# A change to a kernel

A Trainium2 kernel in raw Bass. Each change is traced through the code before it is run; then its result is given, and at the end why.

## The inputs

From the reference program:

~~~python
kernel_name = 'mk_adj_resnorm_d1_adj_r2_9a4e15'
_drawn_inputs = setup_inputs
def setup_inputs(seed: int=0):
    np.random.seed(seed)
    _w = jnp.asarray
    def _rec_inputs():
        import jax
        import jax.numpy as jnp
        _gk = jax.random.key(seed)
        x = 7.22e-05 + 1 * jax.random.normal(jax.random.fold_in(_gk, 1), (128, 128, 512), jnp.float32)
        _a = jax.random.bernoulli(jax.random.fold_in(_gk, 2), 0.03125, (128, 128, 128))
        _a = jnp.logical_or(_a, jnp.eye(128, dtype=bool))
        adj = _a.astype(jnp.int32)
        return (x, adj)
    x, adj = _rec_inputs()
    def _L0_gnn_setup():
        import jax, jax.numpy as jnp
        import numpy as np
        import math
        D_MODEL = 512
        N_HEADS = 16
        D_HEAD = D_MODEL // N_HEADS
        B, S = (4, 1024)
        key = jax.random.key(seed)
        ks = jax.random.split(key, 10)
        x = jax.random.normal(ks[0], (B, S, D_MODEL), dtype=jnp.float32)
        mask = jax.random.randint(ks[1], (B, S, S), 0, 2, dtype=jnp.int32)
        eye = jnp.eye(S, dtype=jnp.int32)[None]
        mask = jnp.maximum(mask, eye)
        std = 1.0 / math.sqrt(D_MODEL)
        Wq = jax.random.normal(ks[2], (D_MODEL, D_MODEL), dtype=jnp.float32) * std
        Wk = jax.random.normal(ks[3], (D_MODEL, D_MODEL), dtype=jnp.float32) * std
        Wv = jax.random.normal(ks[4], (D_MODEL, D_MODEL), dtype=jnp.float32) * std
        Wo = jax.random.normal(ks[5], (D_MODEL, D_MODEL), dtype=jnp.float32) * std
        bq = jnp.zeros((D_MODEL,), dtype=jnp.float32)
        bk = jnp.zeros((D_MODEL,), dtype=jnp.float32)
        bv = jnp.zeros((D_MODEL,), dtype=jnp.float32)
        bo = jnp.zeros((D_MODEL,), dtype=jnp.float32)
        return {'x': x, 'mask': mask, 'Wq': Wq, 'bq': bq, 'Wk': Wk, 'bk': bk, 'Wv': Wv, 'bv': bv, 'Wo': Wo, 'bo': bo}
    _L0_gnn_all = _L0_gnn_setup()
    _L0_gnn_in = {k: v for k, v in _L0_gnn_all.items() if k in ('Wq', 'bq', 'Wk', 'bk', 'Wv', 'bv', 'Wo', 'bo')}
    del _L0_gnn_all
    return {'x': x, 'adj': adj, 'L0_gnn_Wq': _L0_gnn_in['Wq'], 'L0_gnn_bq': _L0_gnn_in['bq'], 'L0_gnn_Wk': _L0_gnn_in['Wk'], 'L0_gnn_bk': _L0_gnn_in['bk'], 'L0_gnn_Wv': _L0_gnn_in['Wv'], 'L0_gnn_bv': _L0_gnn_in['bv'], 'L0_gnn_Wo': _L0_gnn_in['Wo'], 'L0_gnn_bo': _L0_gnn_in['bo']}
def setup_inputs(seed=0):
    import zlib
    import numpy as np
    out = dict(_drawn_inputs(seed))
    spreads = {'L0_gnn_bq': (0.0, 0.1),
     'L0_gnn_bk': (0.0, 0.1),
     'L0_gnn_bv': (0.0, 0.1),
     'L0_gnn_bo': (0.0, 0.1)}
    factors = {}
    for name, (base, spread) in spreads.items():
        noise = np.random.default_rng([zlib.crc32(name.encode()), seed]).standard_normal(out[name].shape)
        drawn = base * np.exp(spread * noise) if base else spread * noise
        out[name] = jnp.asarray(drawn.astype(out[name].dtype))
    for name, factor in factors.items():
        out[name] = (out[name] * factor).astype(out[name].dtype)
    return out
~~~

## The kernel

This version passes the check below.

~~~python
from contextlib import ExitStack
import concourse.bass as bass
from concourse import mybir
ALU = mybir.AluOpType
ACT = mybir.ActivationFunctionType
F32 = mybir.dt.float32
F32R = mybir.dt.float32r
I32 = mybir.dt.int32
AX_X = mybir.AxisListType.X
P = 128
GB = 4
ROUND = 8
DH = 32
MASKED = -3.0e38
EPS = 1e-5
def gnn_attention(nc, x, adj, Wq, bq, Wk, bk, Wv, bv, Wo, bo, out):
    NB, S, D = x.shape
    KC = D // P
    H = D // DH
    HC = H // KC
    TOK = GB * S
    SCALE = float(DH) ** -0.5
    assert S == P and KC == GB == HC == 4 and NB % ROUND == 0
    FIRST, LAST = -ROUND, NB + 1
    BODY = 3
    ROUNDS = (NB - ROUND - BODY) // ROUND
    TAIL = BODY + ROUND * ROUNDS
    with ExitStack() as ctx:
        def sb(name, shape, dt=F32):
            return ctx.enter_context(nc.sbuf_tensor(name, shape, dt))
        def bank(name, shape):
            return ctx.enter_context(nc.psum_tensor(name, shape, F32))
        def sem(name):
            return ctx.enter_context(nc.semaphore(name))
        w_hi = [sb(f"w{w}_hi", [P, KC, D], F32R) for w in "kqvo"]
        w_lo = [sb(f"w{w}_lo", [P, KC, D], F32R) for w in "kqvo"]
        x_in = sb("x_in", [P, 2, TOK])
        xT_raw = sb("xT_raw", [P, TOK])
        xT_hi = [sb(f"xT_hi{i}", [P, KC, TOK], F32R) for i in range(2)]
        xT_lo = [sb(f"xT_lo{i}", [P, KC, TOK], F32R) for i in range(2)]
        qT = [sb(f"qT{i}", [P, KC, TOK]) for i in range(2)]
        q_hi = sb("q_hi", [P, KC, S], F32R)
        q_lo = sb("q_lo", [P, KC, S], F32R)
        k_blocks_hi = sb("k_blocks_hi", [P, KC, HC * S], F32R)
        k_blocks_lo = sb("k_blocks_lo", [P, KC, HC * S], F32R)
        kT = [sb(f"kT{i}", [P, KC, TOK]) for i in range(2)]
        v = sb("v", [P, ROUND, D])
        probs = [sb(f"probs{i}", [P, H, S]) for i in range(2)]
        probsT = sb("probsT", [P, 2 * HC, S])
        oT_hi = sb("oT_hi", [P, KC, S], F32R)
        oT_lo = sb("oT_lo", [P, KC, S], F32R)
        rows = sb("rows", [P, 2, D])
        adj_in = sb("adj_in", [P, 4, S], I32)
        mask_add = sb("mask_add", [P, 2, S])
        ident = sb("ident", [P, P])
        bq_col = sb("bq_col", [P, KC])
        bq_scaled = sb("bq_scaled", [P, KC])
        bk_col = sb("bk_col", [P, KC])
        bv_all = sb("bv_all", [P, D])
        bo_all = sb("bo_all", [P, D])
        neg_max = sb("neg_max", [P, 2, H])
        exp_sum = sb("exp_sum", [P, 2, H])
        inv_sum = sb("inv_sum", [P, 2, H])
        moments = sb("moments", [P, 2, 6])
        mean_var = sb("mean_var", [P, 2, 2])
        var_eps = sb("var_eps", [P, 2])
        rstd = sb("rstd", [P, 2])
        minus_half = sb("minus_half", [P, 1])
        eps = sb("eps", [P, 1])
        scores = bank("scores", [P, KC, HC * S])
        pT_bank = [bank(f"pT_bank{i}", [P, HC * S]) for i in range(2)]
        bank_a = bank("bank_a", [P, D])
        bank_b = bank("bank_b", [P, D])
        w_loaded = [None] + [sem(f"w{w}_loaded") for w in "qvo"]
        wk_loaded = [sem(f"wk_loaded{i}") for i in range(KC)]
        bqk_loaded, bv_loaded, bo_loaded = sem("bqk_loaded"), sem("bv_loaded"), sem("bo_loaded")
        x_loaded = [sem(f"x_loaded{i}") for i in range(2)]
        x_first_loaded = [sem(f"x_first_loaded{i}") for i in range(2)]
        adj_loaded = [sem(f"adj_loaded{i}") for i in range(4)]
        rows_loaded = [sem(f"rows_loaded{i}") for i in range(2)]
        rows_stored = [sem(f"rows_stored{i}") for i in range(2)]
        cleared = sem("cleared")
        ident_ready = sem("ident_ready")
        wk_hi_ready, wk_lo_ready = sem("wk_hi_ready"), sem("wk_lo_ready")
        w_hi_ready, w_lo_ready = sem("w_hi_ready"), sem("w_lo_ready")
        bq_ready = sem("bq_ready")
        xT_done, xT_hi_ready, xT_lo_ready = sem("xT_done"), sem("xT_hi_ready"), sem("xT_lo_ready")
        q_done, q_ready = sem("q_done"), sem("q_ready")
        k_done, k_ready = sem("k_done"), sem("k_ready")
        v_done, v_ready = sem("v_done"), sem("v_ready")
        q_hi_ready, q_lo_ready, mask_ready = sem("q_hi_ready"), sem("q_lo_ready"), sem("mask_ready")
        o_hi_ready, o_lo_ready = sem("o_hi_ready"), sem("o_lo_ready")
        y_done, y_added, bo_added = sem("y_done"), sem("y_added"), sem("bo_added")
        moments_ready, mean_ready = sem("moments_ready"), sem("mean_ready")
        var_ready, rstd_ready, normed = sem("var_ready"), sem("rstd_ready"), sem("normed")
        k_hi_ready, k_lo_ready = sem("k_hi_ready"), sem("k_lo_ready")
        scores_done, masked = sem("scores_done"), sem("masked")
        max_ready, exp_ready = sem("max_ready"), sem("exp_ready")
        inv_ready, probs_ready = sem("inv_ready"), sem("probs_ready")
        pT_done, pT_ready, o_done = sem("pT_done"), sem("pT_ready"), sem("o_done")
        class Step:
            def __init__(self, n, u):
                self.n, self.u = n, u
                self.peeled = isinstance(n, int)
            def has(self, ahead):
                return not self.peeled or 0 <= ROUND * self.n + self.u + ahead < NB
            def slot(self, ahead, slots):
                return (self.u + ahead) % slots
            def group(self, ahead):
                return (self.u + ahead) // GB % 2
            def tokens(self, ahead):
                return slice((self.u + ahead) % GB * P, ((self.u + ahead) % GB + 1) * P)
            def fills(self, ahead, slots):
                return (ROUND // slots) * self.n + (self.u + ahead) // slots + 1
            def batch(self, ahead):
                return ROUND * self.n + (self.u + ahead)
        def wait(eng, semaphore, step, ahead, per=1, more=0):
            if step.peeled:
                upto = per * step.batch(ahead) + (more if per > 1 else 1)
                upto = min(upto, per * NB)
                if upto > 0:
                    eng.wait_ge(semaphore, upto)
            else:
                eng.wait_ge(semaphore, per * ROUND * step.n + (per * (step.u + ahead) + (more if per > 1 else 1)))
        def run(eng, do_step):
            for s in range(FIRST, BODY):
                do_step(Step(s // ROUND, s % ROUND))
            with eng.Fori(0, ROUNDS) as n:
                for u in range(BODY, BODY + ROUND):
                    do_step(Step(n, u))
            for s in range(TAIL, LAST + 1):
                do_step(Step(s // ROUND, s % ROUND))
        block = ctx.enter_context(nc.Block())
        @block.sync
        def _(sp):
            staging = [probs[0][:], probs[1][:], v[:, :GB, :], v[:, GB:, :]]
            def load_x(batch, c, dst, loaded):
                blocks = x[bass.ds(batch, GB)].rearrange("b (k t) (c q f) -> c q t (b k) f", t=DH, q=HC, f=DH)
                for q in range(HC):
                    sp.dma_start(dst[DH * q:DH * (q + 1), :].rearrange("t (b f) -> t b f", f=DH),
                                 blocks[c, q]).then_inc(loaded, 16)
            def load_weight(w, dram):
                flat = staging[w].rearrange("p a b -> p (a b)").rearrange("p (c n) -> p c n", c=KC)
                sp.dma_start(flat, dram.rearrange("(c p) n -> p c n", p=P)).then_inc(w_loaded[w], 16)
            for c in range(KC):
                load_x(0, c, x_in[:, c, :] if c < 2 else rows[:, c - 2, :],
                       x_loaded[c] if c < 2 else x_first_loaded[c - 2])
                sp.dma_start(staging[0].rearrange("p a b -> p (a b)")[:, c * D:(c + 1) * D],
                             Wk[c * P:(c + 1) * P, :]).then_inc(wk_loaded[c], 16)
            sp.dma_start(bk_col[:], bk.rearrange("(c p) -> p c", p=P),
                         allow_slow_non_contiguous=True).then_inc(bqk_loaded, 16)
            sp.dma_start(bq_col[:], bq.rearrange("(c p) -> p c", p=P),
                         allow_slow_non_contiguous=True).then_inc(bqk_loaded, 16)
            load_weight(1, Wq)
            def step(st):
                u = st.u
                if st.has(-1):
                    slot = st.slot(-1, 2)
                    if st.peeled and st.batch(-1) < 2:
                        wait(sp, xT_done, st, 3)
                    else:
                        sp.wait_ge(rows_stored[slot], 16 * (st.fills(-1, 2) - 1))
                    sp.dma_start(rows[:, slot, :],
                                 x[bass.ds(st.batch(-1), 1)].rearrange("b t d -> t (b d)")
                                 ).then_inc(rows_loaded[slot], 16)
                c = (u + 2) % KC
                if st.has(10 - c) and not (st.peeled and st.batch(0) < FIRST + 2):
                    wait(sp, xT_done, st, 8)
                    load_x(st.batch(10 - c), c, x_in[:, c % 2, :], x_loaded[c % 2])
                if st.peeled and st.batch(0) == FIRST + 2:
                    load_weight(2, Wv)
                    sp.dma_start(bv_all[:], bv.partition_broadcast(P)).then_inc(bv_loaded, 16)
                if st.peeled and st.batch(0) == FIRST + 3:
                    load_weight(3, Wo)
                    sp.dma_start(bo_all[:], bo.partition_broadcast(P)).then_inc(bo_loaded, 16)
                if st.has(4):
                    slot = st.slot(4, 4)
                    wait(sp, mask_ready, st, 0)
                    sp.dma_start(adj_in[:, slot, :], adj[bass.ds(st.batch(4), 1)].rearrange("b q k -> q (b k)")
                                 ).then_inc(adj_loaded[slot], 16)
                if st.has(-2):
                    slot = st.slot(-2, 2)
                    wait(sp, normed, st, -2)
                    sp.dma_start(out[bass.ds(st.batch(-2), 1)].rearrange("b t d -> t (b d)"),
                                 rows[:, slot, :]).then_inc(rows_stored[slot], 16)
            run(sp, step)
            for slot in range(2):
                sp.wait_ge(rows_stored[slot], 16 * (NB // 2))
        @block.gpsimd
        def _(pool):
            nc.gpsimd.memset(ident[:], 0.0).then_inc(cleared, 1)
            nc.gpsimd.memset(minus_half[:], -0.5).then_inc(cleared, 1)
            nc.gpsimd.memset(eps[:], EPS).then_inc(cleared, 1)
            pool.wait_ge(cleared, 3)
            nc.gpsimd.affine_select(out=ident[:], in_=ident[:], compare_op=ALU.not_equal, fill=1.0, base=0,
                                    pattern=[[-1, P]], channel_multiplier=1).then_inc(ident_ready, 1)
            nc.gpsimd.memset(k_blocks_hi[:].bitcast(F32), 0.0).then_inc(cleared, 1)
            nc.gpsimd.memset(k_blocks_lo[:].bitcast(F32), 0.0).then_inc(cleared, 1)
            pool.wait_ge(cleared, 5)
            def k_low(st, j):
                rows_j, keys_j = slice(DH * j, DH * (j + 1)), slice(j * S, (j + 1) * S)
                wait(pool, k_lo_ready, st, 1, per=4, more=j)
                wait(pool, k_hi_ready, st, 1, per=4, more=j + 1)
                nc.gpsimd.tensor_tensor(k_blocks_lo[rows_j, :, keys_j], kT[st.group(1)][rows_j, :, st.tokens(1)],
                                        k_blocks_hi[rows_j, :, keys_j].bitcast(F32),
                                        ALU.subtract).then_inc(k_lo_ready, 1)
            def step(st):
                wait(pool, k_lo_ready, st, 0, per=4, more=4)
                if st.has(1):
                    pool.wait_ge(adj_loaded[st.slot(1, 4)], 16 * st.fills(1, 4))
                    wait(pool, masked, st, -1, per=4, more=4)
                if st.has(-2):
                    slot = st.slot(-2, 2)
                    if st.peeled and st.batch(-2) == 0:
                        pool.wait_ge(bo_loaded, 16)
                    pool.wait_ge(rows_loaded[slot], 16 * st.fills(-2, 2))
                    nc.gpsimd.tensor_tensor(rows[:, slot, :], rows[:, slot, :], bo_all[:],
                                            ALU.add).then_inc(bo_added, 1)
                if st.has(1):
                    nc.gpsimd.tensor_scalar(mask_add[:, st.slot(1, 2), :],
                                            adj_in[:, st.slot(1, 4), :],
                                            0.0, MASKED, ALU.is_equal, ALU.mult).then_inc(mask_ready, 1)
                if st.has(1):
                    wait(pool, mask_ready, st, 1)
                    wait(pool, bo_added, st, -2)
                    k_low(st, 0)
                    k_low(st, 1)
                if st.has(-2):
                    two = st.slot(-2, 2)
                    wait(pool, k_lo_ready, st, 1, per=4, more=2)
                    wait(pool, mean_ready, st, -2)
                    nc.gpsimd.tensor_tensor(var_eps[:, two:two + 1], mean_var[:, two, 1:2], eps[:],
                                            ALU.add).then_inc(var_ready, 1)
                    wait(pool, var_ready, st, -2)
                    nc.gpsimd.tensor_tensor(rstd[:, two:two + 1], var_eps[:, two:two + 1], minus_half[:],
                                            ALU.pow).then_inc(rstd_ready, 1)
                if st.has(1):
                    wait(pool, rstd_ready, st, -2)
                    k_low(st, 2)
                    k_low(st, 3)
            run(pool, step)
        @block.scalar
        def _(act):
            staging = [probs[0][:], probs[1][:], v[:, :GB, :], v[:, GB:, :]]
            def wk_hi(c):
                act.wait_ge(wk_loaded[c], 16)
                nc.scalar.activation(w_hi[0][:, c, :], staging[0].rearrange("p a b -> p (a b)")[:, c * D:(c + 1) * D],
                                     ACT.Copy).then_inc(wk_hi_ready, 1)
            def weight_hi(w):
                act.wait_ge(w_loaded[w], 16)
                nc.scalar.activation(w_hi[w][:].rearrange("p c n -> p (c n)"),
                                     staging[w].rearrange("p a b -> p (a b)"),
                                     ACT.Copy).then_inc(w_hi_ready, 1)
            def exps(st, ahead, c):
                two = st.slot(ahead, 2)
                wait(act, max_ready, st, ahead, per=4, more=c + 1)
                for h in range(HC * c, HC * (c + 1)):
                    last = nc.scalar.activation(probs[two][:, h, :], probs[two][:, h, :], ACT.Exp,
                                                bias=neg_max[:, two, h:h + 1],
                                                accum_out=exp_sum[:, two, h:h + 1])
                last.then_inc(exp_ready, 1)
            def k_high(st, heads):
                for j in heads:
                    rows_j = slice(DH * j, DH * (j + 1))
                    nc.scalar.activation(k_blocks_hi[rows_j, :, j * S:(j + 1) * S],
                                         kT[st.group(1)][rows_j, :, st.tokens(1)],
                                         ACT.Copy).then_inc(k_hi_ready, 1)
            def probsT_out(st, c):
                wait(act, pT_done, st, -1, per=4, more=c + 1)
                if c >= 2:
                    wait(act, o_done, st, -1, per=4, more=c - 1)
                nc.scalar.activation(probsT[:, c % 2 * HC:(c % 2 + 1) * HC, :].rearrange("p h q -> p (h q)"),
                                     pT_bank[c % 2][:], ACT.Copy).then_inc(pT_ready, 1)
            def step(st):
                chunk = st.u % GB
                if st.has(-2):
                    wait(act, o_done, st, -2, per=4, more=4)
                    nc.scalar.activation(oT_hi[:].rearrange("p c q -> p (c q)"), bank_a[:],
                                         ACT.Copy).then_inc(o_hi_ready, 1)
                if st.has(-1):
                    if not st.has(3):
                        exps(st, -1, 2)
                    exps(st, -1, 3)
                if st.has(8):
                    if chunk == 0:
                        wait(act, v_done, st, 3)
                    wait(act, xT_done, st, 8)
                    nc.scalar.activation(xT_hi[st.group(8)][:, chunk, :], xT_raw[:],
                                         ACT.Copy).then_inc(xT_hi_ready, 1)
                if st.peeled and st.batch(0) < -GB:
                    wk_hi(chunk)
                if st.peeled and st.batch(0) == -GB - 1:
                    weight_hi(1)
                if st.peeled and st.batch(0) == -GB:
                    act.wait_ge(bqk_loaded, 32)
                    act.wait_ge(bq_ready, 1)
                if st.has(-1) and not st.has(4):
                    for c in range(KC):
                        probsT_out(st, c)
                if st.has(0):
                    exps(st, 0, 0)
                if st.has(4):
                    wait(act, k_done, st, 4)
                    nc.scalar.activation(kT[st.group(4)][:, chunk, :], bank_a[:], ACT.Identity,
                                         bias=bk_col[:, chunk:chunk + 1]).then_inc(k_ready, 1)
                if st.peeled and st.batch(0) == -GB:
                    weight_hi(2)
                if st.peeled and st.batch(0) == -GB + 1:
                    weight_hi(3)
                if st.has(1):
                    if st.peeled and st.batch(0) == -1:
                        act.wait_ge(cleared, 5)
                    wait(act, k_ready, st, 4)
                    wait(act, scores_done, st, 0, per=4, more=4)
                    k_high(st, (0, 1))
                if st.has(0):
                    exps(st, 0, 1)
                if st.has(1):
                    k_high(st, (2, 3))
                if st.has(-1) and st.has(4):
                    probsT_out(st, 0)
                    probsT_out(st, 1)
                if st.has(4):
                    wait(act, q_done, st, 4)
                    nc.scalar.activation(qT[st.group(4)][:, chunk, :], bank_b[:], ACT.Identity,
                                         bias=bq_scaled[:, chunk:chunk + 1], scale=SCALE).then_inc(q_ready, 1)
                if st.has(1):
                    wait(act, q_ready, st, 4)
                    nc.scalar.activation(q_hi[:], qT[st.group(1)][:, :, st.tokens(1)],
                                         ACT.Copy).then_inc(q_hi_ready, 1)
                if st.has(-1) and st.has(4):
                    probsT_out(st, 2)
                    probsT_out(st, 3)
                if st.has(0) and st.has(4):
                    exps(st, 0, 2)
            run(act, step)
        @block.vector
        def _(dve):
            staging = [probs[0][:], probs[1][:], v[:, :GB, :], v[:, GB:, :]]
            def wk_lo(c):
                dve.wait_ge(wk_hi_ready, c + 1)
                nc.vector.tensor_tensor(w_lo[0][:, c, :], staging[0].rearrange("p a b -> p (a b)")[:, c * D:(c + 1) * D],
                                        w_hi[0][:, c, :].bitcast(F32), ALU.subtract).then_inc(wk_lo_ready, 1)
            def weight_lo(w):
                dve.wait_ge(w_hi_ready, w)
                nc.vector.tensor_tensor(w_lo[w][:].rearrange("p c n -> p (c n)"),
                                        staging[w].rearrange("p a b -> p (a b)"),
                                        w_hi[w][:].bitcast(F32).rearrange("p c n -> p (c n)"),
                                        ALU.subtract).then_inc(w_lo_ready, 1)
            def masked_scores(st, c):
                two = st.slot(0, 2)
                wait(dve, scores_done, st, 0, per=4, more=c + 1)
                nc.vector.tensor_tensor(probs[two][:, HC * c:HC * (c + 1), :],
                                        scores[:, c, :].rearrange("p (j k) -> p j k", j=HC),
                                        mask_add[:, two, :].unsqueeze(1).broadcast_to([P, HC, S]),
                                        ALU.add).then_inc(masked, 1)
            def maxima(st, c):
                two = st.slot(0, 2)
                wait(dve, masked, st, 0, per=4, more=c + 1)
                nc.vector.tensor_reduce(neg_max[:, two, HC * c:HC * (c + 1)],
                                        probs[two][:, HC * c:HC * (c + 1), :], axis=AX_X, op=ALU.max,
                                        negate=True).then_inc(max_ready, 1)
            def normalise(st, ahead, c):
                two = st.slot(ahead, 2)
                heads = slice(HC * c, HC * (c + 1))
                wait(dve, exp_ready, st, ahead, per=4, more=c + 1)
                nc.vector.reciprocal(inv_sum[:, two, heads], exp_sum[:, two, heads]).then_inc(inv_ready, 1)
                wait(dve, inv_ready, st, ahead, per=4, more=c + 1)
                nc.vector.tensor_tensor(probs[two][:, heads, :], probs[two][:, heads, :],
                                        inv_sum[:, two, heads].unsqueeze(2).broadcast_to([P, HC, S]),
                                        ALU.mult).then_inc(probs_ready, 1)
            def step(st):
                chunk, two = st.u % GB, st.slot(0, 2)
                slot = half = st.slot(-2, 2)
                if st.has(-2):
                    wait(dve, o_hi_ready, st, -2)
                    nc.vector.tensor_tensor(oT_lo[:].rearrange("p c q -> p (c q)"), bank_a[:],
                                            oT_hi[:].bitcast(F32).rearrange("p c q -> p (c q)"),
                                            ALU.subtract).then_inc(o_lo_ready, 1)
                if st.has(8):
                    src = x_in[:, chunk % 2, :]
                    if st.peeled and st.batch(8) in (2, 3):
                        src = rows[:, chunk - 2, :]
                        dve.wait_ge(x_first_loaded[chunk - 2], 16 * HC)
                    elif st.peeled and st.batch(8) < 2:
                        dve.wait_ge(x_loaded[chunk], 16 * HC)
                    else:
                        dve.wait_ge(x_loaded[chunk % 2], 16 * HC * (st.fills(8, 2) - 1))
                    wait(dve, xT_lo_ready, st, 7)
                    nc.vector.transpose(xT_raw[:], src).then_inc(xT_done, 1)
                if st.has(0):
                    wait(dve, mask_ready, st, 0)
                    masked_scores(st, 0)
                    masked_scores(st, 1)
                    maxima(st, 0)
                    maxima(st, 1)
                    masked_scores(st, 2)
                    masked_scores(st, 3)
                if st.has(-1):
                    normalise(st, -1, 2)
                    normalise(st, -1, 3)
                if st.has(0):
                    maxima(st, 2)
                if st.has(-2):
                    wait(dve, y_done, st, -2)
                    wait(dve, bo_added, st, -2)
                    nc.vector.tensor_tensor(rows[:, slot, :], bank_b[:], rows[:, slot, :],
                                            ALU.add).then_inc(y_added, 1)
                    wait(dve, y_added, st, -2)
                    nc.vector.bn_stats(moments[:, half, :], rows[:, slot, :]).then_inc(moments_ready, 1)
                if st.has(-2):
                    wait(dve, moments_ready, st, -2)
                if st.has(0):
                    maxima(st, 3)
                if st.has(-2):
                    nc.vector.bn_aggr(mean_var[:, half, :], moments[:, half, :]).then_inc(mean_ready, 1)
                if st.has(8):
                    wait(dve, xT_hi_ready, st, 8)
                    nc.vector.tensor_tensor(xT_lo[st.group(8)][:, chunk, :],
                                            xT_raw[:],
                                            xT_hi[st.group(8)][:, chunk, :].bitcast(F32),
                                            ALU.subtract).then_inc(xT_lo_ready, 1)
                if st.peeled and st.batch(0) < -GB:
                    wk_lo(chunk)
                if st.peeled and st.batch(0) == -GB - 1:
                    dve.wait_ge(bqk_loaded, 32)
                    nc.vector.tensor_scalar(bq_scaled[:], bq_col[:], SCALE, None, ALU.mult).then_inc(bq_ready, 1)
                    weight_lo(1)
                if st.peeled and st.batch(0) == -GB:
                    weight_lo(2)
                    dve.wait_ge(bv_loaded, 16)
                if st.peeled and st.batch(0) == -GB + 1:
                    weight_lo(3)
                if st.has(0):
                    normalise(st, 0, 0)
                    normalise(st, 0, 1)
                if st.has(-2):
                    wait(dve, rstd_ready, st, -2)
                    nc.vector.tensor_scalar(rows[:, slot, :], rows[:, slot, :], mean_var[:, half, 0:1],
                                            rstd[:, half:half + 1], ALU.subtract, ALU.mult).then_inc(normed, 1)
                if st.has(1):
                    wait(dve, q_hi_ready, st, 1)
                    nc.vector.tensor_tensor(q_lo[:], qT[st.group(1)][:, :, st.tokens(1)], q_hi[:].bitcast(F32),
                                            ALU.subtract).then_inc(q_lo_ready, 1)
                if st.has(4):
                    wait(dve, v_done, st, 4)
                    nc.vector.tensor_tensor(v[:, st.slot(4, ROUND), :], bank_b[:], bv_all[:],
                                            ALU.add).then_inc(v_ready, 1)
            run(dve, step)
        @block.tensor
        def _(pe):
            pe.wait_ge(ident_ready, 1)
            def three_passes(dst, left, right, before_chunk=lambda c: None):
                for c in range(KC):
                    before_chunk(c)
                    for a, b in ((0, 0), (0, 1), (1, 0)):
                        last = nc.tensor.matmul(dst, left[a](c), right[b](c), start=(c == 0 and a == b),
                                                stop=(c == KC - 1 and a == 1))
                return last
            def scores_of(st, c):
                wait(pe, masked, st, -1, per=4, more=c + 1)
                nc.tensor.matmul(scores[:, c, :], q_hi[:, c, :], k_blocks_hi[:, c, :], start=True, stop=False)
                nc.tensor.matmul(scores[:, c, :], q_hi[:, c, :], k_blocks_lo[:, c, :], start=False, stop=False)
                nc.tensor.matmul(scores[:, c, :], q_lo[:, c, :], k_blocks_hi[:, c, :], start=False,
                                 stop=True).then_inc(scores_done, 1)
            def probs_transposed(st, c):
                two = st.slot(-1, 2)
                wait(pe, probs_ready, st, -1, per=4, more=c + 1)
                wait(pe, pT_ready, st, -1, per=4, more=c - 1)
                for j in range(HC):
                    last = nc.tensor.transpose(pT_bank[c % 2][:, j * S:(j + 1) * S],
                                               probs[two][:, HC * c + j, :], ident[:])
                last.then_inc(pT_done, 1)
            def attention_out(st, c):
                wait(pe, pT_ready, st, -1, per=4, more=c + 1)
                for j in range(HC):
                    h = HC * c + j
                    last = nc.tensor.matmul(bank_a[DH * j:DH * (j + 1), c * S:(c + 1) * S],
                                            v[:, st.slot(-1, ROUND), DH * h:DH * (h + 1)],
                                            probsT[:, c % 2 * HC + j, :], start=True, stop=True,
                                            tile_position=(0, DH * j))
                last.then_inc(o_done, 1)
            def step(st):
                chunk = st.u % GB
                cols = st.tokens(0)
                g = st.group(4)
                if st.has(0):
                    wait(pe, k_lo_ready, st, 0, per=4, more=4)
                    wait(pe, q_lo_ready, st, 0)
                    for c in range(KC):
                        scores_of(st, c)
                if st.has(4):
                    first = st.peeled and st.batch(4) == 0
                    if chunk == 0 and not first:
                        wait(pe, xT_lo_ready, st, 7)
                    if st.has(-2):
                        wait(pe, o_lo_ready, st, -2)
                    else:
                        wait(pe, k_ready, st, 3)
                    def chunk_ready(c):
                        if first:
                            pe.wait_ge(xT_lo_ready, c + 1)
                            pe.wait_ge(wk_lo_ready, c + 1)
                    three_passes(bank_a[:], [lambda c: w_hi[0][:, c, cols], lambda c: w_lo[0][:, c, cols]],
                                 [lambda c: xT_hi[g][:, c, :], lambda c: xT_lo[g][:, c, :]],
                                 chunk_ready).then_inc(k_done, 1)
                if st.has(-2):
                    if st.peeled and st.batch(-2) == 0:
                        pe.wait_ge(w_lo_ready, 3)
                    wait(pe, o_lo_ready, st, -2)
                    wait(pe, v_ready, st, 3)
                    wait(pe, y_added, st, -3)
                    three_passes(bank_b[:], [lambda c: oT_hi[:, c, :], lambda c: oT_lo[:, c, :]],
                                 [lambda c: w_hi[3][:, c, :], lambda c: w_lo[3][:, c, :]]).then_inc(y_done, 1)
                if st.has(-1):
                    probs_transposed(st, 0)
                    probs_transposed(st, 1)
                if st.has(4):
                    if st.peeled and st.batch(4) == 0:
                        pe.wait_ge(w_lo_ready, 1)
                    wait(pe, y_added, st, -2)
                    wait(pe, v_ready, st, 3)
                    three_passes(bank_b[:], [lambda c: w_hi[1][:, c, cols], lambda c: w_lo[1][:, c, cols]],
                                 [lambda c: xT_hi[g][:, c, :], lambda c: xT_lo[g][:, c, :]]).then_inc(q_done, 1)
                if st.has(-1):
                    wait(pe, k_ready, st, 4)
                    wait(pe, o_lo_ready, st, -2)
                    wait(pe, v_ready, st, -1)
                    attention_out(st, 0)
                    attention_out(st, 1)
                    probs_transposed(st, 2)
                    probs_transposed(st, 3)
                if st.has(4):
                    wait(pe, q_ready, st, 4)
                    if st.peeled and st.batch(4) == 0:
                        pe.wait_ge(w_lo_ready, 2)
                    three_passes(bank_b[:], [lambda c: xT_hi[g][:, c, cols], lambda c: xT_lo[g][:, c, cols]],
                                 [lambda c: w_hi[2][:, c, :], lambda c: w_lo[2][:, c, :]]).then_inc(v_done, 1)
                if st.has(-1):
                    attention_out(st, 2)
                    attention_out(st, 3)
            run(pe, step)
_INS = ['x', 'adj', 'L0_gnn_Wq', 'L0_gnn_bq', 'L0_gnn_Wk', 'L0_gnn_bk', 'L0_gnn_Wv', 'L0_gnn_bv',
        'L0_gnn_Wo', 'L0_gnn_bo']
def kernel(**inputs):
    import numpy as _np
    import concourse.bacc as _bacc
    from concourse import mybir as _mybir
    from concourse.bass_utils import run_bass_kernel_spmd as _run
    nc = _bacc.Bacc("TRN2", target_bir_lowering=False, num_devices=1)
    arrays, args = {}, []
    for name in _INS:
        a = _np.ascontiguousarray(inputs[name])
        arrays[f"in_{name}_dram"] = a
        args.append(nc.dram_tensor(f"in_{name}_dram", a.shape, _mybir.dt.from_np(a.dtype), kind="ExternalInput").ap())
    shape = arrays["in_x_dram"].shape
    args.append(nc.dram_tensor("out_dram", shape, _mybir.dt.float32, kind="ExternalOutput").ap())
    gnn_attention(nc, *args)
    r = _run(nc, [arrays], core_ids=[0])
    return r.results[0]["out_dram"]
~~~

## The check

Each version is built for the chip and then run in the instruction-level simulator with its race detector on. The run must end, and the outputs must be finite and agree with the reference within bounds. A version can fail by a data race, a semaphore race, a deadlock, NaN or inf, wrong values, a read of memory that it has not written, or a refusal by the build. The simulator fills memory that was never written with NaN and refuses most reads of bytes that still belong to an earlier tile. The race detector takes semaphore waits and drains, with what follows from them, as order. Queue order serves between TensorE's matmuls and transposes, except in the row-tile case below; on another engine it does not order a compute instruction's write after an earlier compute instruction's read, whatever the distance. It also counts as data races, when nothing orders them, two engines on one PSUM bank and 32-partition quadrant, reads included; two matmuls from different row tiles of one tiling mode into one bank and quadrant; and two Pool instructions in which different Q7 cores both read or both write the same 16 partitions, the cores being counted from each operand's start partition. A wait on an engine's compute instruction covers its earlier compute instructions. Most reads of SBUF or PSUM bytes last written under another tensor's name are refused, padding included.

## Change 1, to the kernel above

~~~diff
--- before.py
+++ after.py
@@ -71,8 +71,7 @@
         pT_bank = [bank(f"pT_bank{i}", [P, HC * S]) for i in range(2)]
         bank_a = bank("bank_a", [P, D])
         bank_b = bank("bank_b", [P, D])
-        w_loaded = [None] + [sem(f"w{w}_loaded") for w in "qvo"]
-        wk_loaded = [sem(f"wk_loaded{i}") for i in range(KC)]
+        w_loaded = [[sem(f"w{w}_loaded{i}") for i in range(KC)] for w in "kqvo"]
         bqk_loaded, bv_loaded, bo_loaded = sem("bqk_loaded"), sem("bv_loaded"), sem("bo_loaded")
         x_loaded = [sem(f"x_loaded{i}") for i in range(2)]
         x_first_loaded = [sem(f"x_first_loaded{i}") for i in range(2)]
@@ -81,7 +80,6 @@
         rows_stored = [sem(f"rows_stored{i}") for i in range(2)]
         cleared = sem("cleared")
         ident_ready = sem("ident_ready")
-        wk_hi_ready, wk_lo_ready = sem("wk_hi_ready"), sem("wk_lo_ready")
         w_hi_ready, w_lo_ready = sem("w_hi_ready"), sem("w_lo_ready")
         bq_ready = sem("bq_ready")
         xT_done, xT_hi_ready, xT_lo_ready = sem("xT_done"), sem("xT_hi_ready"), sem("xT_lo_ready")
@@ -98,6 +96,8 @@
         max_ready, exp_ready = sem("max_ready"), sem("exp_ready")
         inv_ready, probs_ready = sem("inv_ready"), sem("probs_ready")
         pT_done, pT_ready, o_done = sem("pT_done"), sem("pT_ready"), sem("o_done")
+        def w_staged(w, c):
+            return probs[w][:, HC * c:HC * (c + 1), :].rearrange("p h k -> p (h k)") if w < 2 else v[:, GB * (w - 2) + c, :]
         class Step:
             def __init__(self, n, u):
                 self.n, self.u = n, u
@@ -122,6 +122,8 @@
                     eng.wait_ge(semaphore, upto)
             else:
                 eng.wait_ge(semaphore, per * ROUND * step.n + (per * (step.u + ahead) + (more if per > 1 else 1)))
+        def v_bank(st):
+            return bank_b if st.has(-1) else pT_bank[0]
         def run(eng, do_step):
             for s in range(FIRST, BODY):
                 do_step(Step(s // ROUND, s % ROUND))
@@ -133,20 +135,18 @@
         block = ctx.enter_context(nc.Block())
         @block.sync
         def _(sp):
-            staging = [probs[0][:], probs[1][:], v[:, :GB, :], v[:, GB:, :]]
             def load_x(batch, c, dst, loaded):
                 blocks = x[bass.ds(batch, GB)].rearrange("b (k t) (c q f) -> c q t (b k) f", t=DH, q=HC, f=DH)
                 for q in range(HC):
                     sp.dma_start(dst[DH * q:DH * (q + 1), :].rearrange("t (b f) -> t b f", f=DH),
                                  blocks[c, q]).then_inc(loaded, 16)
-            def load_weight(w, dram):
-                flat = staging[w].rearrange("p a b -> p (a b)").rearrange("p (c n) -> p c n", c=KC)
-                sp.dma_start(flat, dram.rearrange("(c p) n -> p c n", p=P)).then_inc(w_loaded[w], 16)
+            def load_weight(w, dram, chunks=range(KC)):
+                for c in chunks:
+                    sp.dma_start(w_staged(w, c), dram[c * P:(c + 1) * P, :]).then_inc(w_loaded[w][c], 16)
             for c in range(KC):
                 load_x(0, c, x_in[:, c, :] if c < 2 else rows[:, c - 2, :],
                        x_loaded[c] if c < 2 else x_first_loaded[c - 2])
-                sp.dma_start(staging[0].rearrange("p a b -> p (a b)")[:, c * D:(c + 1) * D],
-                             Wk[c * P:(c + 1) * P, :]).then_inc(wk_loaded[c], 16)
+                load_weight(0, Wk, [c])
             sp.dma_start(bk_col[:], bk.rearrange("(c p) -> p c", p=P),
                          allow_slow_non_contiguous=True).then_inc(bqk_loaded, 16)
             sp.dma_start(bq_col[:], bq.rearrange("(c p) -> p c", p=P),
@@ -241,16 +241,10 @@
             run(pool, step)
         @block.scalar
         def _(act):
-            staging = [probs[0][:], probs[1][:], v[:, :GB, :], v[:, GB:, :]]
-            def wk_hi(c):
-                act.wait_ge(wk_loaded[c], 16)
-                nc.scalar.activation(w_hi[0][:, c, :], staging[0].rearrange("p a b -> p (a b)")[:, c * D:(c + 1) * D],
-                                     ACT.Copy).then_inc(wk_hi_ready, 1)
-            def weight_hi(w):
-                act.wait_ge(w_loaded[w], 16)
-                nc.scalar.activation(w_hi[w][:].rearrange("p c n -> p (c n)"),
-                                     staging[w].rearrange("p a b -> p (a b)"),
-                                     ACT.Copy).then_inc(w_hi_ready, 1)
+            def weight_hi(w, chunks=range(KC)):
+                for c in chunks:
+                    act.wait_ge(w_loaded[w][c], 16)
+                    nc.scalar.activation(w_hi[w][:, c, :], w_staged(w, c), ACT.Copy).then_inc(w_hi_ready, 1)
             def exps(st, ahead, c):
                 two = st.slot(ahead, 2)
                 wait(act, max_ready, st, ahead, per=4, more=c + 1)
@@ -265,6 +259,9 @@
                     nc.scalar.activation(k_blocks_hi[rows_j, :, j * S:(j + 1) * S],
                                          kT[st.group(1)][rows_j, :, st.tokens(1)],
                                          ACT.Copy).then_inc(k_hi_ready, 1)
+            def q_high(st):
+                nc.scalar.activation(q_hi[:], qT[st.group(1)][:, :, st.tokens(1)],
+                                     ACT.Copy).then_inc(q_hi_ready, 1)
             def probsT_out(st, c):
                 wait(act, pT_done, st, -1, per=4, more=c + 1)
                 if c >= 2:
@@ -278,8 +275,6 @@
                     nc.scalar.activation(oT_hi[:].rearrange("p c q -> p (c q)"), bank_a[:],
                                          ACT.Copy).then_inc(o_hi_ready, 1)
                 if st.has(-1):
-                    if not st.has(3):
-                        exps(st, -1, 2)
                     exps(st, -1, 3)
                 if st.has(8):
                     if chunk == 0:
@@ -288,15 +283,29 @@
                     nc.scalar.activation(xT_hi[st.group(8)][:, chunk, :], xT_raw[:],
                                          ACT.Copy).then_inc(xT_hi_ready, 1)
                 if st.peeled and st.batch(0) < -GB:
-                    wk_hi(chunk)
+                    weight_hi(0, [chunk])
                 if st.peeled and st.batch(0) == -GB - 1:
                     weight_hi(1)
                 if st.peeled and st.batch(0) == -GB:
                     act.wait_ge(bqk_loaded, 32)
                     act.wait_ge(bq_ready, 1)
-                if st.has(-1) and not st.has(4):
-                    for c in range(KC):
-                        probsT_out(st, c)
+                if not st.has(4):
+                    if st.has(-1):
+                        probsT_out(st, 0)
+                        probsT_out(st, 1)
+                    if st.has(1):
+                        wait(act, scores_done, st, 0, per=4, more=4)
+                        k_high(st, range(HC))
+                        q_high(st)
+                    if st.has(0):
+                        exps(st, 0, 0)
+                    if st.has(-1):
+                        probsT_out(st, 2)
+                        probsT_out(st, 3)
+                    if st.has(0):
+                        exps(st, 0, 1)
+                        exps(st, 0, 2)
+                    return
                 if st.has(0):
                     exps(st, 0, 0)
                 if st.has(4):
@@ -317,7 +326,7 @@
                     exps(st, 0, 1)
                 if st.has(1):
                     k_high(st, (2, 3))
-                if st.has(-1) and st.has(4):
+                if st.has(-1):
                     probsT_out(st, 0)
                     probsT_out(st, 1)
                 if st.has(4):
@@ -326,27 +335,20 @@
                                          bias=bq_scaled[:, chunk:chunk + 1], scale=SCALE).then_inc(q_ready, 1)
                 if st.has(1):
                     wait(act, q_ready, st, 4)
-                    nc.scalar.activation(q_hi[:], qT[st.group(1)][:, :, st.tokens(1)],
-                                         ACT.Copy).then_inc(q_hi_ready, 1)
-                if st.has(-1) and st.has(4):
+                    q_high(st)
+                if st.has(-1):
                     probsT_out(st, 2)
                     probsT_out(st, 3)
-                if st.has(0) and st.has(4):
+                if st.has(0):
                     exps(st, 0, 2)
             run(act, step)
         @block.vector
         def _(dve):
-            staging = [probs[0][:], probs[1][:], v[:, :GB, :], v[:, GB:, :]]
-            def wk_lo(c):
-                dve.wait_ge(wk_hi_ready, c + 1)
-                nc.vector.tensor_tensor(w_lo[0][:, c, :], staging[0].rearrange("p a b -> p (a b)")[:, c * D:(c + 1) * D],
-                                        w_hi[0][:, c, :].bitcast(F32), ALU.subtract).then_inc(wk_lo_ready, 1)
-            def weight_lo(w):
-                dve.wait_ge(w_hi_ready, w)
-                nc.vector.tensor_tensor(w_lo[w][:].rearrange("p c n -> p (c n)"),
-                                        staging[w].rearrange("p a b -> p (a b)"),
-                                        w_hi[w][:].bitcast(F32).rearrange("p c n -> p (c n)"),
-                                        ALU.subtract).then_inc(w_lo_ready, 1)
+            def weight_lo(w, chunks=range(KC)):
+                for c in chunks:
+                    dve.wait_ge(w_hi_ready, KC * w + c + 1)
+                    nc.vector.tensor_tensor(w_lo[w][:, c, :], w_staged(w, c), w_hi[w][:, c, :].bitcast(F32),
+                                            ALU.subtract).then_inc(w_lo_ready, 1)
             def masked_scores(st, c):
                 two = st.slot(0, 2)
                 wait(dve, scores_done, st, 0, per=4, more=c + 1)
@@ -377,6 +379,9 @@
                     nc.vector.tensor_tensor(oT_lo[:].rearrange("p c q -> p (c q)"), bank_a[:],
                                             oT_hi[:].bitcast(F32).rearrange("p c q -> p (c q)"),
                                             ALU.subtract).then_inc(o_lo_ready, 1)
+                if st.has(-1) and not st.has(4):
+                    normalise(st, -1, 2)
+                    normalise(st, -1, 3)
                 if st.has(8):
                     src = x_in[:, chunk % 2, :]
                     if st.peeled and st.batch(8) in (2, 3):
@@ -396,7 +401,7 @@
                     maxima(st, 1)
                     masked_scores(st, 2)
                     masked_scores(st, 3)
-                if st.has(-1):
+                if st.has(-1) and st.has(4):
                     normalise(st, -1, 2)
                     normalise(st, -1, 3)
                 if st.has(0):
@@ -421,7 +426,7 @@
                                             xT_hi[st.group(8)][:, chunk, :].bitcast(F32),
                                             ALU.subtract).then_inc(xT_lo_ready, 1)
                 if st.peeled and st.batch(0) < -GB:
-                    wk_lo(chunk)
+                    weight_lo(0, [chunk])
                 if st.peeled and st.batch(0) == -GB - 1:
                     dve.wait_ge(bqk_loaded, 32)
                     nc.vector.tensor_scalar(bq_scaled[:], bq_col[:], SCALE, None, ALU.mult).then_inc(bq_ready, 1)
@@ -444,15 +449,17 @@
                                             ALU.subtract).then_inc(q_lo_ready, 1)
                 if st.has(4):
                     wait(dve, v_done, st, 4)
-                    nc.vector.tensor_tensor(v[:, st.slot(4, ROUND), :], bank_b[:], bv_all[:],
+                    nc.vector.tensor_tensor(v[:, st.slot(4, ROUND), :], v_bank(st)[:], bv_all[:],
                                             ALU.add).then_inc(v_ready, 1)
             run(dve, step)
         @block.tensor
         def _(pe):
             pe.wait_ge(ident_ready, 1)
-            def three_passes(dst, left, right, before_chunk=lambda c: None):
+            def three_passes(dst, left, right, first_use_of=None):
                 for c in range(KC):
-                    before_chunk(c)
+                    if first_use_of is not None:
+                        pe.wait_ge(w_lo_ready, KC * first_use_of + c + 1)
+                        pe.wait_ge(xT_lo_ready, c + 1)
                     for a, b in ((0, 0), (0, 1), (1, 0)):
                         last = nc.tensor.matmul(dst, left[a](c), right[b](c), start=(c == 0 and a == b),
                                                 stop=(c == KC - 1 and a == 1))
@@ -483,6 +490,7 @@
             def step(st):
                 chunk = st.u % GB
                 cols = st.tokens(0)
+                first = st.peeled and st.batch(4) == 0
                 g = st.group(4)
                 if st.has(0):
                     wait(pe, k_lo_ready, st, 0, per=4, more=4)
@@ -490,38 +498,36 @@
                     for c in range(KC):
                         scores_of(st, c)
                 if st.has(4):
-                    first = st.peeled and st.batch(4) == 0
                     if chunk == 0 and not first:
                         wait(pe, xT_lo_ready, st, 7)
                     if st.has(-2):
                         wait(pe, o_lo_ready, st, -2)
                     else:
                         wait(pe, k_ready, st, 3)
-                    def chunk_ready(c):
-                        if first:
-                            pe.wait_ge(xT_lo_ready, c + 1)
-                            pe.wait_ge(wk_lo_ready, c + 1)
                     three_passes(bank_a[:], [lambda c: w_hi[0][:, c, cols], lambda c: w_lo[0][:, c, cols]],
                                  [lambda c: xT_hi[g][:, c, :], lambda c: xT_lo[g][:, c, :]],
-                                 chunk_ready).then_inc(k_done, 1)
+                                 first_use_of=0 if first else None).then_inc(k_done, 1)
                 if st.has(-2):
                     if st.peeled and st.batch(-2) == 0:
-                        pe.wait_ge(w_lo_ready, 3)
+                        pe.wait_ge(w_lo_ready, KC * 4)
                     wait(pe, o_lo_ready, st, -2)
                     wait(pe, v_ready, st, 3)
                     wait(pe, y_added, st, -3)
                     three_passes(bank_b[:], [lambda c: oT_hi[:, c, :], lambda c: oT_lo[:, c, :]],
                                  [lambda c: w_hi[3][:, c, :], lambda c: w_lo[3][:, c, :]]).then_inc(y_done, 1)
                 if st.has(-1):
+                    if st.peeled and st.batch(-1) == 0:
+                        wait(pe, v_ready, st, 3)
                     probs_transposed(st, 0)
                     probs_transposed(st, 1)
                 if st.has(4):
-                    if st.peeled and st.batch(4) == 0:
-                        pe.wait_ge(w_lo_ready, 1)
-                    wait(pe, y_added, st, -2)
-                    wait(pe, v_ready, st, 3)
+                    if st.has(-2):
+                        wait(pe, y_added, st, -2)
+                    else:
+                        wait(pe, q_ready, st, 3)
                     three_passes(bank_b[:], [lambda c: w_hi[1][:, c, cols], lambda c: w_lo[1][:, c, cols]],
-                                 [lambda c: xT_hi[g][:, c, :], lambda c: xT_lo[g][:, c, :]]).then_inc(q_done, 1)
+                                 [lambda c: xT_hi[g][:, c, :], lambda c: xT_lo[g][:, c, :]],
+                                 first_use_of=1 if first else None).then_inc(q_done, 1)
                 if st.has(-1):
                     wait(pe, k_ready, st, 4)
                     wait(pe, o_lo_ready, st, -2)
@@ -531,11 +537,13 @@
                     probs_transposed(st, 2)
                     probs_transposed(st, 3)
                 if st.has(4):
-                    wait(pe, q_ready, st, 4)
-                    if st.peeled and st.batch(4) == 0:
-                        pe.wait_ge(w_lo_ready, 2)
-                    three_passes(bank_b[:], [lambda c: xT_hi[g][:, c, cols], lambda c: xT_lo[g][:, c, cols]],
-                                 [lambda c: w_hi[2][:, c, :], lambda c: w_lo[2][:, c, :]]).then_inc(v_done, 1)
+                    if st.has(-1):
+                        wait(pe, q_ready, st, 4)
+                    else:
+                        wait(pe, v_ready, st, 3)
+                    three_passes(v_bank(st)[:], [lambda c: xT_hi[g][:, c, cols], lambda c: xT_lo[g][:, c, cols]],
+                                 [lambda c: w_hi[2][:, c, :], lambda c: w_lo[2][:, c, :]],
+                                 first_use_of=2 if first else None).then_inc(v_done, 1)
                 if st.has(-1):
                     attention_out(st, 2)
                     attention_out(st, 3)
~~~

### Trace

1. Diff, in order.
- `w_loaded` becomes a 4x4 list; `wk_loaded`, `wk_hi_ready` and `wk_lo_ready` go away.
- `w_staged(w, c)`: a [P, 512] view of `probs[w]` (w<2) or of `v` slot 4(w-2)+c.
- `v_bank(st)`: `bank_b` if `has(-1)`, else `pT_bank[0]`.
- SP: weights load in four chunks.
- ACT: `weight_hi` by chunk, `q_high` helper, a new branch for `not st.has(4)` that ends in `return`, `exps(st, -1, 2)` removed.
- DVE: `weight_lo` by chunk; `normalise(st, -1, 2/3)` moved before the masked scores when `not has(4)`; V add reads `v_bank(st)`.
- PE: `first_use_of` waits, `w_lo_ready` 16 before Y, a `v_ready` wait before the first transposes, changed waits before Q and V.

2. Shapes and names. `probs[w][:, 4c:4c+4, :]` flattens to [P, 512]; `v[:, slot, :]` is [P, 512]; `dram[128c:128c+128, :]` is [128, 512]. These are the same bytes the old flat view addressed. Each of the 16 semaphores receives one DMA of 16 and is waited at 16, so no two DMAs share one. About 70 semaphores are declared, against the 256 on the core, of which some are reserved. No SBUF tensor is added, and PSUM still has 4+2+1+1 = 8 banks.

3. Counts on `w_hi_ready`. ACT issues w=0 chunks at steps -8..-5 (1..4), w=1 at -5 (5..8), w=2 at -4 (9..12), w=3 at -3 (13..16). DVE waits `KC * w + c + 1` and issues in the same order, so `w_lo_ready` counts alike. PE waits 1..4 for K, 5..8 for Q, 9..12 for V, and 16 before the first Y. All agree.

4. Does the early `return` cut the prologue? `has(4)` is also false at steps -8..-5. There the branch has `has(-1)`, `has(0)` and `has(1)` all false, and `weight_hi(0, [chunk])` and `weight_hi(1)` stand above it. `weight_hi(2)` runs at step -4 and `weight_hi(3)` at -3, where `has(4)` is true (batches 0 and 1). Nothing is lost.

5. Is staging overwritten too soon? At step -4 DVE writes `v` slot 0, which held Wv chunk 0. ACT's read is covered by the wait on `w_hi_ready`. DVE's own earlier read needs an ordered path: PE waits `w_lo_ready` 9..12 before finishing V, and DVE waits `v_done` 1. Slot 4 (Wo chunk 0) is written at step 0. `weight_lo(3)` precedes the `v_ready` increment of step -3, PE waits on that before the V of step -2, and `v_done` carries it back. For `probs`, the masked write follows `scores_done`, behind PE's waits for w=0 and w=1.

6. Startup cycle at step -4? PE does K after `w_lo_ready` 4; ACT takes `k_done`, then issues `weight_hi(2)`; DVE can finish `weight_lo(2)`; PE Q needs only 5..8, V needs 9..12. ACT waits `q_done` after `weight_hi(2)`, and DVE waits `v_done` after `weight_lo(2)`. At -3, ACT reaches `weight_hi(3)` after `k_done` 2, which needs only `k_ready` 1. No cycle.

7. `pT_bank[0]` as V bank. Steps -4..0 use it, since `has(-1)` is false at step 0 (batch -1). V at step s waits `wait(pe, v_ready, st, 3)`: at -4 nothing, at -3 value 1, at 0 value 4, so DVE has read the previous V. The first transposes into this bank come at step 1, where `pT_ready` with more=-1 gives no wait. Does anything protect V of batch 4? Under `st.batch(-1) == 0`, PE waits `v_ready` for batch 4, value 5, reached by DVE at the end of step 0. That add needs `q_hi_ready` from ACT's step 0, not from PE's step 1, so this closes the bank conflict without a cycle.

8. `bank_b`. Steps -4..0 put only Q in it. Q at step s waits `q_ready` for batch(3): 1 at -3, 4 at 0, 5 at step 1. V at step 1 enters `bank_b` after `q_ready` of batch 5 (6). Y at step 2 waits `v_ready` for batch 5. Q at step 2 waits `y_added` for batch 0; the dropped `v_ready` wait is already made by Y. V at step 2 waits `q_ready` 7. A middle trip, s=50: Y after `v_ready` 54, Q after `y_added` 49, V after `q_ready` 55. Each access is ordered.

9. `xT_hi` reuse. At step 0 ACT waits `v_done` for batch 3 (4) before overwriting group 0. V is the last reader on PE, so dropping V's early `q_ready` wait exposes nothing.

10. `exps` coverage. Formerly chunk 2 moved to the next step when `has(4)` was false. Now ACT step 123 ends with chunk 2 of 123; step 124 does 123/3, then 124/0, 124/1, 124/2; step 128 does 127/3 alone. `exp_ready` grows in head order without gap or duplicate.

11. Tail reads of ACT's own writes. `k_high` at 124 reads `kT` of batch 125 without `k_ready`. Steps 122 and 123 waited `k_ready` 127 and 128, covering batches to 127; step 123 also waited `q_ready` 128 before `q_high`. Overwriting `k_blocks_hi` and `q_hi` at s=124 follows `scores_done` 4*124+4; PE began those scores after `k_lo_ready` and `q_lo_ready` of 124, so the Pool and DVE reads are covered too. Pool's `k_blocks_lo` write inherits this through `k_hi_ready`.

12. Tail deadlock, s=124. ACT: o_hi(122), exps(123,3). DVE: o_lo(122), normalise(123,2) and (123,3), both met. PE: scores(124), Y(122), transposes 0 and 1 of 123, whose `probs_ready` came at step 123. ACT: probsT 0 and 1, k_high, q_high, exps(124,0), which needs DVE's maxima 0 after scores. PE: attention_out 0 and 1, transposes 2 and 3, already normalised. ACT: probsT 2 and 3 after `o_done` 1 and 2 of the batch, then exps 1 and 2. DVE's Y add precedes maxima 3 but needs only PE's Y and Pool's `bo_added`. DVE's rstd wait needs Pool's k_low 0 and 1, fed by k_high. The chain always advances. Step 128 repeats it without new scores.

13. Moved normalise. It writes `inv_sum` and `probs` of s-1. DVE's old read of that `inv_sum` slot, for s-3, fed PE through `probs_ready` and returned through `scores_done(s-1)`, waited one step before. ACT's rewrite of `exp_sum` for s follows `max_ready`, later in DVE's queue than the old reciprocal. `probs` slot s is rewritten after `scores_done(s)`, behind PE's transposes of s-2.

14. PSUM rules. The Trainium skill's PSUM page counts any two engines in one bank and quadrant as a collision, reads included. DVE's V read of `pT_bank[0]` meets no ACT access before step 1's transposes. V's first matmul has start=True, so stale `has_written` bits are cleared.

15. Forecast: no fault survives. The riskiest new access is V in `pT_bank[0]` followed by the first probability transposes; it is closed by `wait(pe, v_ready, st, 3)` under `st.batch(-1) == 0`. The next riskiest is the reordered ACT tail, whose chain closes in step 12. A pass is expected.

Verdict before the run: it passes the check (chance of passing: 91 in 100).

### Result

The version passed the check.

## Why change 1 passed

A near version failed with a data race:

~~~text
PsumBankConflict: PSUM bank conflict (core 0): PE WRITE(bank_b) and the earlier Activation READ(bank_b) both use PSUM bank 7, partitions 0-31, and nothing orders them: the earlier instruction is Activation instruction #19 and engine PE is only synchronized with Activation instructions through #18.
Prior Instruction I-1399 : ACT Activation wait:S[q_done]>=1 out=[dt.float32@qT0_set:[[2048, 128], [1, 512]]] in=[dt.float32@bank_b_set:[[512, 128], [1, 512]], dt.float32@bq_scaled_set:[[4, 128], [1, 1]], 0.1767766952966369, 0] func=ActivationFunctionType.Identity  update:S[q_ready]++1
[cut]
~~~

From that version to this one:

~~~diff
--- before.py
+++ after.py
@@ -522,6 +522,8 @@
                     probs_transposed(st, 1)
                 if st.has(4):
-                    wait(pe, y_added, st, -2)
-                    wait(pe, v_ready, st, 3)
+                    if st.has(-2):
+                        wait(pe, y_added, st, -2)
+                    else:
+                        wait(pe, q_ready, st, 3)
                     three_passes(bank_b[:], [lambda c: w_hi[1][:, c, cols], lambda c: w_lo[1][:, c, cols]],
                                  [lambda c: xT_hi[g][:, c, :], lambda c: xT_lo[g][:, c, :]],
~~~

The easiest place to break was `bank_b` in the steps where `has(-1)` is false. Change 1 sends V to `pT_bank[0]` through `v_bank(st)` there and drops V's `wait(pe, q_ready, st, 4)`. In the earlier kernel that wait, ahead of V on PE's queue, also kept the next Q off ACT's read of `bank_b`. Now only Q uses the bank from step -4 to step 0. The line that holds is `wait(pe, q_ready, st, 3)` under `else`: at step -3 it asks for 1, ACT's read of batch 0.

The near version had `y_added` for batch -5, which emits nothing, and `v_ready` at 1, which covers DVE's read of `pT_bank[0]`, not ACT's of `bank_b`. Its message names Activation #19, ACT's read of `bank_b` into `qT0` with `q_done>=1`. Counting activations: 12 through step -5, then `xT_hi` 13, `kT` 14, `weight_hi(2)` 15 to 18, the Q read 19. PE's V waits on `w_lo_ready` up to 12 reach exactly #18. The PE write is Q of batch 1: only Q writes `bank_b` in these steps, and from step -2 K's wait for `k_ready` 2 would cover #19.

The deciding rule, two engines on one PSUM bank and quadrant need an order, comes from the message and from the Trainium skill's PSUM page.

The other new sharing, V then transposes in `pT_bank[0]`, rests on `wait(pe, v_ready, st, 3)` under `st.batch(-1) == 0`; its removal was not run.

On a chip. No chip run of this version is shown, and a pass in the simulator leaves that open.

The trace in hindsight. The forecast was right. Step 8 decides it: Q at step s waits `q_ready` at 1 for step -3, 4 for step 0 and 5 at step 1, which recounts correctly and is what the near version lacked. Step 15 ranked the `pT_bank[0]` handover as the riskiest access, closed by its own wait; the near run instead exposed the `bank_b` one, which step 8 had closed. Recounted and sound: weight counts 4, 8, 12, 16; `v_ready` 5 before the first transposes; 69 semaphores; the tail order at 124. The pass settles, for the simulator, the tail reorder of steps 10 to 13 and the startup chain of step 6.

To carry over. When a change moves one user of a PSUM bank elsewhere and drops its waits, check whether the next writer of the old bank relied on them to follow another engine's read, starting with the first peeled steps where batch-based waits emit nothing.
